# A change to a kernel

A Trainium2 kernel in Tile for eight cores. Each change is traced through the code before it is run; then its result is given, and at the end why.

## The inputs

From the reference program:

~~~python
kernel_name = 'mk_macaron_d1_jaxref_r4_3ccc56'
~~~

The reference program's inputs, by name, type and shape, before any split over the cores:

~~~text
L0_attn_x: bfloat16 [8, 512, 256]
L0_attn_wq_w: bfloat16 [256, 256]
L0_attn_wk_w: bfloat16 [256, 256]
L0_attn_wv_w: bfloat16 [256, 256]
L0_attn_q_norm_w: bfloat16 [256]
L0_attn_k_norm_w: bfloat16 [256]
L0_attn_alpha_w: bfloat16 [1, 16384]
L0_attn_theta_w: bfloat16 [1, 16384]
L0_attn_eta_w: bfloat16 [1, 16384]
L0_attn_mem_w0: bfloat16 [512, 256]
L0_attn_mem_w1: bfloat16 [256, 512]
L0_attn_mem_ln_w: bfloat16 [256]
L0_ffn_router_w: bfloat16 [256, 8]
L0_ffn_router_b: bfloat16 [8]
L0_ffn_sw1: bfloat16 [256, 512]
L0_ffn_sb1: bfloat16 [512]
L0_ffn_sw2: bfloat16 [512, 256]
L0_ffn_sb2: bfloat16 [256]
L0_ffn_rw1: bfloat16 [8, 256, 512]
L0_ffn_rb1: bfloat16 [8, 512]
L0_ffn_rw2: bfloat16 [8, 512, 256]
L0_ffn_rb2: bfloat16 [8, 256]
~~~

## The kernel

This version passes the check below. Parts that the changes do not touch are left out, as marked.

~~~python
from concourse import mybir
from concourse.masks import make_identity
BF = mybir.dt.bfloat16
F32 = mybir.dt.float32
I32 = mybir.dt.int32
ALU = mybir.AluOpType
ACT = mybir.ActivationFunctionType
AX = mybir.AxisListType.X
G8 = [list(range(8))]
AXES = ("core_a", "core_b", "hbm")
NCH = 8
MAGIC = 1585592812.0 + 30000.0
# ... lines 13 to 19 left out
def kernel(tc, ins, outs):
    nc = tc.nc
    out = outs[0]
    I = lambda n: ins["L0_" + n][:]
    V, S, P, T = nc.vector, nc.scalar, nc.gpsimd, nc.tensor
    with tc.sbuf_pool(name="const", bufs=1) as cp, tc.sbuf_pool(name="wk", bufs=1) as wk, \
            tc.sbuf_pool(name="wk2", bufs=2) as wk2, tc.sbuf_pool(name="sm", bufs=2) as sm, \
            tc.psum_pool(name="ps", bufs=1) as pp:
        UPT = ["hps", "ysum"]
        def ct(shape, dt, name):
# ... lines 30 to 69 stand in the diff
        V.memset(onesD[:], 1.0 / 256)
        onesf = ct([128, 128], F32, "onesf")
        V.memset(onesf[:], 1.0)
        ones1 = ct([1, 128], BF, "ones1")
        V.memset(ones1[:], 1.0)
# ... lines 75 to 78 left out
        mhalf = ct([128, 1], F32, "mhalf")
        V.memset(mhalf[:], -0.5)
        phalf = ct([128, 1], F32, "phalf")
        V.memset(phalf[:], 0.5)
        def rsq(dst, src, scale, eps, n):
# ... lines 84 to 167 stand in the diff
            mx = sm.tile([128, 8], F32, name="mx")
# ... lines 169 to 175 stand in the diff
            den = sm.tile([128, 8], F32, name="den")
            V.tensor_scalar(out=den[:], in0=th[:], scalar1=-1.0, scalar2=1.0, op0=ALU.mult, op1=ALU.add)
            V.reciprocal(den[:], den[:])
            ex = sm.tile([128, 8], F32, name="ex")
# ... lines 180 to 218 stand in the diff
        nrm_all = [ct([128, 8, 2], F32, f"nrm{t}") for t in range(NCH)]
        dln_all = [ct([128, 8, 2], F32, f"dln{t}") for t in range(NCH)]
        kk_all = [ct([128, 2048], BF, f"kka{t}") for t in range(NCH)]
        kT_all = [t_[:, 0:1024].rearrange("p (k R n) -> p k R n", k=2, R=8) for t_ in kk_all]
        ktm_all = [t_[:, 1024:2048].rearrange("p (b d) -> p b d", b=4) for t_ in kk_all]
# ... lines 224 to 229 left out
        fX = [kk_all[j][:].rearrange("p (R d) -> p R d", R=8) for j in range(4)]
        shared = [t_[:] for t_ in nrm_all + dln_all + kk_all + yr + dyT_all + dytm_all + sc_all + [fW0, fW1]]
        X1 = ct([128, 4, 256], F32, "X1")
        ktm = ct([128, 4, 256], BF, "ktm")
# ... lines 234 to 237 left out
        xn2Ts = ct([128, 4, 2, 128], BF, "xn2Ts")
        beta = ct([128, 8], F32, "beta")
        eta = ct([128, 8], F32, "eta")
        cth = ct([128, 8], F32, "cth")
        with tc.collective(replica_groups=G8, shared_outs=shared, sems=70) as cc:
            semi = [0]
            def bc(dst, src, acq, **kw):
                s_ = cc.sems[semi[0]]
                semi[0] += 1
                n = cc.remote_dma_broadcast_einops(dst, src, remote_sem=s_, **kw)
                cc.wait_inc(s_, n, acquire=[acq])
            def rms_a(nm, j, dn):
                ps = dn([128, 256], F32, "pj")
                for k in range(2):
                    T.matmul(ps[:], lhsT=xn2Ts[:, j, k, :], rhs=wT[nm][:, k, :], start=(k == 0), stop=(k == 1))
                th = wk.tile([128, 256], F32, name="pth")
                S.activation(th[:], ps[:], ACT.Tanh, scale=0.5)
                return ps, th
            def rms_b(ps, th):
                u = sm.tile([128, 256], F32, name="pu_")
                V.scalar_tensor_tensor(out=u[:], in0=th[:], scalar=1.0, in1=ps[:], op0=ALU.add, op1=ALU.mult)
                return u
            def rms_c(u):
                ms = sm.tile([128, 1], F32, name="ms")
                jk = wk.tile([128, 256], BF, name="junk")
                S.activation(jk[:], u[:], ACT.Square, accum_out=ms[:])
                return ms
            def rms_d(ms):
                r = sm.tile([128, 1], F32, name="pr")
                rsq(r[:], ms[:], 1.0 / 256, 4e-6, 1)
                return r
# ... lines 269 to 387 stand in the diff
            eh = 1e-6
            import struct
            bits = struct.unpack("<I", struct.pack("<f", eh))[0]
            hi_ = struct.unpack("<f", struct.pack("<I", bits & 0xFFFF0000))[0]
            V.memset(epsr[:], eh - hi_)
            V.memset(epsr[0:1], hi_)
            E = None
            Sx = lnS = None
            clip = None
            HAs = hps = None
            def b2_(a):
# ... lines 399 to 407 stand in the diff
                ct_ = cth[:, t:t + 1]
                last = t == NCH - 1
                kTt = kT_all[t]
                if t == 0:
                    hps = pp.tile([128, 512], F32, name="hps", tag="hps")
                    for h in range(2):
                        for k in range(2):
                            T.matmul(hps[64 * h:64 * h + 64, 0:256], lhsT=Wb[:, 64 * k:64 * k + 64], rhs=kTt[:, k, 4 * h:4 * h + 4, :].rearrange("p b n -> p (b n)"), start=(k == 0), stop=(k == 1))
                    Hc = hps[:, 0:256]
                else:
                    Hs = wk2.tile([128, 256], F32, name="Hs")
                    V.scalar_tensor_tensor(out=Hs[:], in0=hps[:, 256:512], scalar=clip[:], in1=HAs[:], op0=ALU.mult, op1=ALU.add)
                    Hc = Hs[:]
                    Wn = wk2.tile([128, 512], BF, name="Wb")
                    V.scalar_tensor_tensor(out=Wn[:, 256:512], in0=gp[:, 256:512], scalar=clip[:], in1=A[:, 256:512], op0=ALU.mult, op1=ALU.add)
                tT = wk2.tile([128, 256], F32, name="tT")
                S.activation(tT[:], Hc, ACT.Tanh, scale=0.5)
                uT = wk2.tile([128, 256], BF, name="uT")
                V.scalar_tensor_tensor(out=uT[:], in0=tT[:], scalar=1.0, in1=Hc, op0=ALU.add, op1=ALU.mult)
                W1T = Wb if t == 0 else Wn
                ysend = wk2.tile([128, 8, 2, 64], BF, name="ysend")
# ... lines 429 to 445 left out
                if t > 0:
# ... lines 447 to 454 left out
                    lnS, Wb, lnM = lnSn, Wn, lnN
# ... lines 456 to 471 left out
                V.tensor_tensor(out=L2[:], in0=cln[:], in1=lnM[:], op=ALU.mult)
                ncln = sm.tile([128, 2], F32, name="ncln")
                V.tensor_scalar(out=ncln[:], in0=cln[:], scalar1=-1.0, scalar2=None, op0=ALU.mult)
                LA = wk.tile([128, 2, 64], F32, name="LA")
                L2b = wk.tile([128, 2, 128], BF, name="L2b")
                cVK = wk.tile([128, 2, 64], F32, name="cVK")
                for k in range(2):
                    V.tensor_scalar(out=LA[:, k, :], in0=VK[:, t, k, :], scalar1=cln[:, k:k + 1], scalar2=None, op0=ALU.mult)
                    S.activation(L2b[:, k, :], onesD[:], ACT.Copy, scale=L2[:, k:k + 1])
                if t > 0:
                    S.activation(cG[:, 256:512], gp[:, 256:512], ACT.Copy, scale=clip[:])
                    Mn = wk2.tile([128, 512], F32, name="M")
                    P.tensor_tensor(out=Mn[:], in0=A[:], in1=cG[:], op=ALU.add)
                    if E is None:
                        Sn = cG
                    else:
                        Sn = wk2.tile([128, 512], F32, name="Sn")
                        P.tensor_tensor(out=Sn[:], in0=E[:], in1=cG[:], op=ALU.add)
                    Sx, M = Sn, Mn
                sg = wk2.tile([128, 256], F32, name="sg")
                V.tensor_scalar(out=sg[:], in0=t2[:], scalar1=0.5, scalar2=0.5, op0=ALU.mult, op1=ALU.add)
                htm = wk2.tile([128, 4, 2, 64], BF, name="htm")
# ... lines 494 to 500 stand in the diff
                yv = ysum[:, 0:128].rearrange("p (k n) -> p k n", k=2)
                y2 = wk.tile([128, 2, 64], BF, name="y2")
                S.activation(y2[:], yv, ACT.Square)
                lay = wk.tile([128, 2, 64], BF, name="lay")
                V.tensor_tensor(out=lay[:], in0=LA[:], in1=yv, op=ALU.mult)
                T.matmul(S1, lhsT=onesD[:], rhs=y2[:, 0, :], start=False, stop=False)
                T.matmul(S1, lhsT=onesD[:], rhs=y2[:, 1, :], start=False, stop=True)
                for k in range(2):
                    T.matmul(S2, lhsT=L2b[:, k, :], rhs=y2[:, k, :], start=(k == 0), stop=(k == 1))
                for k in range(2):
                    T.matmul(S3, lhsT=onesD[:], rhs=lay[:, k, :], start=(k == 0), stop=(k == 1))
                L2y = wk.tile([128, 2, 64], F32, name="L2y")
# ... lines 513 to 519 stand in the diff
                V.scalar_tensor_tensor(out=q2[:], in0=q1[:], scalar=-1.0 / (RC * RC), in1=S1, op0=ALU.mult, op1=ALU.mult)
                V.scalar_tensor_tensor(out=q3[:], in0=q2[:], scalar=RP, in1=q2[:], op0=ALU.add, op1=ALU.mult)
                V.scalar_tensor_tensor(out=r[:], in0=q3[:], scalar=RQ, in1=z0[:], op0=ALU.add, op1=ALU.mult)
                p_, r2, q_, r3, t_ = map(st64, ("p_", "r2", "q_", "r3", "t_"))
                u1 = wk.tile([128, 2, 64], F32, name="u1")
                u2 = wk.tile([128, 2, 64], F32, name="u2")
                V.tensor_tensor(out=p_[:], in0=r[:], in1=S2, op=ALU.mult)
                V.tensor_tensor(out=r2[:], in0=r[:], in1=r[:], op=ALU.mult)
                P.tensor_tensor(out=u2[:], in0=LA[:], in1=b2_(r[:]), op=ALU.mult)
                V.tensor_tensor(out=q_[:], in0=p_[:], in1=S3, op=ALU.subtract)
                V.tensor_tensor(out=r3[:], in0=r2[:], in1=r[:], op=ALU.mult)
                V.tensor_tensor(out=u1[:], in0=L2y[:], in1=b2_(r2[:]), op=ALU.mult)
                V.tensor_tensor(out=t_[:], in0=q_[:], in1=r3[:], op=ALU.mult)
                V.tensor_tensor(out=u1[:], in0=u2[:], in1=u1[:], op=ALU.subtract)
                v_ = wk.tile([128, 2, 64], F32, name="v_")
                V.tensor_tensor(out=v_[:], in0=b2_(t_[:]), in1=yv, op=ALU.mult)
                dyT = wk.tile([128, 2, 64], BF, name="dyT")
                V.tensor_tensor(out=dyT[:], in0=v_[:], in1=u1[:], op=ALU.add)
                dva, dma = dyT_all[t % 2], dytm_all[t % 2]
                bc(dva[:], dyT[:], dva[:], repeat="R p k f -> S p k R f")
                tpd = pp.tile([128, 512], BF, name="tpd", tag="misc")
                for k in range(2):
                    T.transpose(tpd[0:64, 128 * k:128 * k + 128], dyT[:, k, :], ident[:])
                dytm = wk.tile([64, 256], BF, name="dytm")
                S.copy(dytm[:], tpd[0:64, 0:256])
                bc(dma[:], dytm[:], dma[:], repeat="R (a b) f -> S (R a) b f", sizes=dict(b=4))
                a_ = wk2.tile([128, 4, 64], F32, name="a_")
                V.scalar_tensor_tensor(out=a_[:], in0=sgv, scalar=1.0, in1=htm[:, :, 0, :], op0=ALU.subtract, op1=ALU.mult)
                ds = wk2.tile([128, 4, 64], F32, name="ds")
                P.tensor_tensor(out=ds[:], in0=sgv, in1=a_[:], op=ALU.subtract)
                P.tensor_copy(htm[:, :, 1, :], htm[:, :, 0, :])
                A = wk2.tile([128, 512], F32, name="A")
                lnA = sm.tile([128, 2], F32, name="lnA")
                if t == 0:
                    E = lnE = None
                    S.activation(A[:], M[:], ACT.Copy, scale=be_)
                    V.tensor_scalar(out=lnA[:], in0=lnM[:], scalar1=be_, scalar2=None, op0=ALU.mult)
                else:
                    E = wk.tile([128, 512], F32, name="E")
                    lnE = sm.tile([128, 2], F32, name="lnE")
                    S.activation(E[:], Sx[:], ACT.Copy, scale=et_)
# ... lines 561 to 570 stand in the diff
                        for h in range(2):
                            for k in range(2):
                                T.matmul(hps[64 * h:64 * h + 64, c:c + 256], lhsT=src[:, 64 * k:64 * k + 64], rhs=kTn[:, k, 4 * h:4 * h + 4, :].rearrange("p b n -> p (b n)"), start=(k == 0), stop=(k == 1))
                    Ab = wk2.tile([128, 128], BF, name="Ab")
                    V.tensor_copy(Ab[:], A[:, 0:128])
                    hmm(Ab, 0)
                    HAs = wk2.tile([128, 256], F32, name="HAs")
                    S.copy(HAs[:], hps[:, 0:256])
                yh = wk.tile([128, 2, 64], F32, name="yh")
                V.tensor_tensor(out=yh[:], in0=b2_(r[:]), in1=yv, op=ALU.mult)
                dsend = sm.tile([128, 2], F32, name="dsend")
                e1 = wk.tile([128, 2, 64], F32, name="e1")
                for k in range(2):
                    V.scalar_tensor_tensor(out=e1[:, k, :], in0=yh[:, k, :], scalar=ncln[:, k:k + 1], in1=cVK[:, k, :], op0=ALU.mult, op1=ALU.add)
                for k in range(2):
                    e2 = wk.tile([128, 64], F32, name="e2")
                    V.scalar_tensor_tensor(out=e2[:], in0=e1[:, k, :], scalar=1.0, in1=yh[:, k, :], op0=ALU.mult, op1=ALU.mult, accum_out=dsend[:, k:k + 1])
                dhp = pp.tile([128, 2, 256], F32, name="dhp", tag="yp0")
                dh = dhp[:, 0, :].rearrange("p (b n) -> p b n", n=64)
                dv = dva[:].rearrange("p k R (a b) -> p k b (R a)", b=4)
                for b in range(4):
                    for k in range(2):
                        T.matmul(dh[:, b, :], lhsT=dv[:, k, b], rhs=Wb[:, 128 + 64 * k:192 + 64 * k], start=(k == 0), stop=(k == 1))
# ... lines 594 to 598 left out
                jk = wk2.tile([128, 256], BF, name="gjunk")
                for k in range(2):
                    for b in range(4):
                        T.matmul(gp[:, 128 + 64 * k:192 + 64 * k], lhsT=dma[:, b, 128 * k:128 * k + 128], rhs=htm[:, b, 0, :], start=(b == 0), stop=(b == 3))
                S.activation(jk[:, 128:256], gp[:, 128:256], ACT.Square, accum_out=nsend[:, 0:1])
                for k in range(2):
                    for b in range(4):
                        T.matmul(gp[:, 64 * k:64 * k + 64], lhsT=ktm_all[t][:, b, 128 * k:128 * k + 128], rhs=dH[:, b, :], start=(b == 0), stop=(b == 3))
                S.activation(jk[:, 0:128], gp[:, 0:128], ACT.Square, accum_out=nsend[:, 1:2])
                bc(nrm_all[t][:], nsend[:], nrm_all[t][:], repeat="R p f -> S p R f")
                if not last:
                    Gb = wk2.tile([128, 128], BF, name="Gb")
                    V.tensor_copy(Gb[:], gp[:, 0:128])
                red = sm.tile([128, 2], F32, name="red")
                V.reduce_sum(out=red[:], in_=dln_all[t][:].rearrange("p R c -> p c R"), axis=AX)
                dq = sm.tile([128, 1], F32, name="dq")
                dqj = sm.tile([128, 2], F32, name="dqj")
                V.scalar_tensor_tensor(out=dqj[:], in0=red[:], scalar=1.0, in1=red[:], op0=ALU.mult, op1=ALU.mult, accum_out=dq[:])
                if not last:
                    hmm(Gb, 256)
                tps = pp.tile([128, 32], F32, name="tps", tag="misc")
                T.matmul(tps[:, 16:17], lhsT=onesf[:], rhs=dq[:], start=True, stop=True)
# ... lines 621 to 635 stand in the diff
            V.scalar_tensor_tensor(out=lnN[:], in0=red[:], scalar=clip[:], in1=lnA[:], op0=ALU.mult, op1=ALU.add)
            Wb, lnM = Wn, lnN
            bc(fW0[:], Wb[:, 0:128].rearrange("p (k n) -> p k n", k=2), fW0[:], repeat="R p k f -> S p k R f")
            bc(fW1[:], Wb[0:64, 256:512], fW1[:], repeat="R (a b) f -> S (R a) b f", sizes=dict(b=4))
            lnd = wk.tile([128, 2, 128], F32, name="lnd")
            lnp = pp.tile([128, 512], F32, name="lnp", tag="misc")
            for k in range(2):
                V.tensor_scalar(out=lnd[:, k, :], in0=ident[:], scalar1=lnM[:, k:k + 1], scalar2=None, op0=ALU.mult)
                T.matmul(lnp[:, 128 * k:128 * k + 128], lhsT=onesf[:], rhs=lnd[:, k, :], start=True, stop=True)
# ... lines 645 to 674 stand in the diff
~~~

## The check

Each version is built for the chip and then run in the instruction-level simulator with its race detector on. The run must end, and the outputs must be finite and agree with the reference within bounds. A version can fail by a data race, a semaphore race, a deadlock, NaN or inf, wrong values, a read of memory that it has not written, or a refusal by the build. The simulator fills memory that was never written with NaN and refuses most reads of bytes that still belong to an earlier tile. Tile gives a tile its slot at its first write; tiles of one tag take their slots in the order in which the code first writes them, while other ready work may be reordered; a deadlock over slots is found when the kernel is built.

## Change 1, to the kernel above

~~~diff
--- before.py
+++ after.py
@@ -30,40 +30,48 @@
             return cp.tile(shape, dt, name=name)
         X0 = ct([128, 4, 256], BF, "X0")
         nc.sync.dma_start(out=X0[:], in_=I("attn_x")[0].rearrange("(j p) d -> p j d", p=128))
+        warm = ct([128, 1], F32, "warm")
+        V.memset(warm[:], 0.0)
+        S.activation(warm[:], warm[:], ACT.Gelu)
         rw = ct([128, 2, 8], BF, "rw")
         nc.sync.dma_start(out=rw[:], in_=I("ffn_router_w").rearrange("(k p) e -> p k e", p=128))
         rbr = ct([1, 8], BF, "rbr")
         nc.sync.dma_start(out=rbr[:], in_=I("ffn_router_b").unsqueeze(0))
         b1raw = ct([36, 128], BF, "b1raw")
+        b2 = ct([9, 256], BF, "b2")
         nc.sync.dma_start(out=b1raw[0:32], in_=I("ffn_rb1").rearrange("e (m p) -> (e m) p", p=128))
-        nc.sync.dma_start(out=b1raw[32:36], in_=I("ffn_sb1").rearrange("(m p) -> m p", p=128))
-        b2 = ct([9, 256], BF, "b2")
-        nc.sync.dma_start(out=b2[0:8], in_=I("ffn_rb2"))
-        nc.sync.dma_start(out=b2[8:9], in_=I("ffn_sb2").unsqueeze(0))
+        nc.scalar.dma_start(out=b1raw[32:36], in_=I("ffn_sb1").rearrange("(m p) -> m p", p=128))
+        nc.scalar.dma_start(out=b2[0:8], in_=I("ffn_rb2"))
+        nc.scalar.dma_start(out=b2[8:9], in_=I("ffn_sb2").unsqueeze(0))
         w1 = [ct([128, 2, 512], BF, f"w1_{e}") for e in range(9)]
         w2 = [ct([128, 4, 256], BF, f"w2_{e}") for e in range(9)]
+        wraw = {nm: ct([128, 2, 256], BF, f"w{nm}raw") for nm in ("q", "k", "v")}
+        m0raw = ct([64, 256], BF, "m0raw")
+        m1raw = ct([128, 2, 64], BF, "m1raw")
+        aw = ct([128, 3, 256], BF, "aw")
+        nraw = ct([1, 2, 256], BF, "nraw")
+        lnraw = ct([2, 128], BF, "lnraw")
+        def load_w(nm):
+            nc.sync.dma_start(out=wraw[nm][:], in_=I(f"attn_w{nm}_w").rearrange("(k p) h -> p k h", p=128))
         for e in range(9):
             s1 = I("ffn_rw1")[e] if e < 8 else I("ffn_sw1")
             s2 = I("ffn_rw2")[e] if e < 8 else I("ffn_sw2")
             nc.sync.dma_start(out=w1[e][:], in_=s1.rearrange("(k p) h -> p k h", p=128))
             nc.sync.dma_start(out=w2[e][:], in_=s2.rearrange("(k p) h -> p k h", p=128))
-        wraw = {}
-        for nm in ("q", "k", "v"):
-            wraw[nm] = ct([128, 2, 256], BF, f"w{nm}raw")
-            nc.sync.dma_start(out=wraw[nm][:], in_=I(f"attn_w{nm}_w").rearrange("(k p) h -> p k h", p=128))
-        m0raw = ct([64, 256], BF, "m0raw")
-        nc.sync.dma_start(out=m0raw[:], in_=I("attn_mem_w0"))
-        m1raw = ct([128, 2, 64], BF, "m1raw")
-        nc.sync.dma_start(out=m1raw[:], in_=I("attn_mem_w1").rearrange("(k p) h -> p k h", p=128))
-        aw = ct([128, 3, 256], BF, "aw")
-        for i, nm in enumerate(("alpha", "eta", "theta")):
-            for h in range(2):
-                nc.sync.dma_start(out=aw[64 * h:64 * h + 64, i, :], in_=I(f"attn_{nm}_w")[0].rearrange("(n d) -> n d", d=256))
-        nraw = ct([1, 2, 256], BF, "nraw")
-        nc.sync.dma_start(out=nraw[:, 0, :], in_=I("attn_q_norm_w").unsqueeze(0))
-        nc.sync.dma_start(out=nraw[:, 1, :], in_=I("attn_k_norm_w").unsqueeze(0))
-        lnraw = ct([2, 128], BF, "lnraw")
-        nc.sync.dma_start(out=lnraw[:], in_=I("attn_mem_ln_w").rearrange("(k p) -> k p", p=128))
+            if e == 1:
+                for i, nm in enumerate(("alpha", "eta", "theta")):
+                    for h in range(2):
+                        nc.scalar.dma_start(out=aw[64 * h:64 * h + 64, i, :], in_=I(f"attn_{nm}_w")[0].rearrange("(n d) -> n d", d=256))
+                nc.scalar.dma_start(out=nraw[:, 0, :], in_=I("attn_q_norm_w").unsqueeze(0))
+                nc.scalar.dma_start(out=nraw[:, 1, :], in_=I("attn_k_norm_w").unsqueeze(0))
+                nc.scalar.dma_start(out=lnraw[:], in_=I("attn_mem_ln_w").rearrange("(k p) -> k p", p=128))
+            if e == 4:
+                load_w("k")
+                load_w("v")
+            if e == 6:
+                nc.sync.dma_start(out=m0raw[:], in_=I("attn_mem_w0"))
+                nc.sync.dma_start(out=m1raw[:], in_=I("attn_mem_w1").rearrange("(k p) h -> p k h", p=128))
+        load_w("q")
         ident = ct([128, 128], BF, "ident")
         make_identity(nc, ident[:])
         onesD = ct([128, 128], BF, "onesD")
@@ -84,84 +92,82 @@
             tmp = sm.tile([128, n], F32, name=f"rsq{n}")
             V.tensor_scalar(out=tmp[:], in0=src, scalar1=scale, scalar2=eps, op0=ALU.mult, op1=ALU.add)
             P.tensor_tensor(out=dst, in0=tmp[:], in1=mhalf[:].broadcast_to((128, n)), op=ALU.pow)
-        def tp(dst, src, k, m, eng):
-            t_ = pp.tile([128, 512], BF, name="tpp", tag=UPT[eng])
+        class Cyc:
+            def __init__(self, tags):
+                self.tags, self.i = tags, 0
+            def __call__(self, shape, dt, name):
+                self.i += 1
+                return pp.tile(shape, dt, name=name, tag=self.tags[self.i % len(self.tags)])
+        pro_up, pro_dn = Cyc(["bu0", "bu1", "hps", "ysum"]), Cyc(["bd", "yp0", "yp1", "misc"])
+        def tp(dst, src, k, m, q=pro_dn):
+            t_ = q([128, 512], BF, "tpp")
             T.transpose(t_[0:m, 0:k], src, ident[0:k, 0:k])
-            (S.copy if eng else V.tensor_copy)(dst, t_[0:m, 0:k])
+            V.tensor_copy(dst, t_[0:m, 0:k])
         b1 = ct([128, 36], F32, "b1")
-        tp(b1[:], b1raw[:], 36, 128, 0)
-        wT = {}
-        for nm in ("q", "k", "v"):
-            wT[nm] = ct([128, 2, 256], BF, f"w{nm}T")
-            for a in range(2):
-                for b in range(2):
-                    tp(wT[nm][:, a, 128 * b:128 * b + 128], wraw[nm][:, b, 128 * a:128 * a + 128], 128, 128, b)
+        wT = {nm: ct([128, 2, 256], BF, f"w{nm}T") for nm in ("q", "k", "v")}
         lnM = ct([128, 2], F32, "lnM0")
-        tp(lnM[:], lnraw[:], 2, 128, 0)
         nbc = ct([128, 2, 256], F32, "nbc")
-        nps = pp.tile([128, 512], F32, name="nps", tag=UPT[0])
-        T.matmul(nps[:], lhsT=ones1[:], rhs=nraw[:].rearrange("o a d -> o (a d)"), start=True, stop=True)
-        V.tensor_copy(nbc[:].rearrange("p a d -> p (a d)"), nps[:])
         Wb = wk2.tile([128, 512], BF, name="Wb")
         M = wk2.tile([128, 512], F32, name="M")
-        for k in range(2):
-            tp(Wb[:, 64 * k:64 * k + 64], m0raw[:, 128 * k:128 * k + 128], 64, 128, 0)
-            dupw = sm.tile([128, 2, 64], BF, name="dupw")
-            V.tensor_copy(dupw[:], m1raw[:, k, :].unsqueeze(1).broadcast_to((128, 2, 64)))
-            tp(Wb[:, 256 + 128 * k:384 + 128 * k], dupw[:].rearrange("p a b -> p (a b)"), 128, 128, 1)
-        V.tensor_copy(Wb[:, 128:256], m1raw[:].rearrange("p a b -> p (a b)"))
-        V.tensor_copy(M[:], Wb[:])
-        def layernorm(X, split, res):
+        def prep_w(nm):
+            for a in range(2):
+                t_ = pro_dn([128, 256], BF, "tpp")
+                for b in range(2):
+                    T.transpose(t_[:, 128 * b:128 * b + 128], wraw[nm][:, b, 128 * a:128 * a + 128], ident[:])
+                V.tensor_copy(wT[nm][:, a, :], t_[:])
+        def prep_misc():
+            tp(lnM[:], lnraw[:], 2, 128)
+            nps = pro_dn([128, 512], F32, "nps")
+            T.matmul(nps[:], lhsT=ones1[:], rhs=nraw[:].rearrange("o a d -> o (a d)"), start=True, stop=True)
+            V.tensor_copy(nbc[:].rearrange("p a d -> p (a d)"), nps[:])
+        def prep_mem():
+            for k in range(2):
+                tp(Wb[:, 64 * k:64 * k + 64], m0raw[:, 128 * k:128 * k + 128], 64, 128)
+                dupw = sm.tile([128, 2, 64], BF, name="dupw")
+                P.tensor_copy(dupw[:], m1raw[:, k, :].unsqueeze(1).broadcast_to((128, 2, 64)))
+                tp(Wb[:, 256 + 128 * k:384 + 128 * k], dupw[:].rearrange("p a b -> p (a b)"), 128, 128)
+            P.tensor_copy(Wb[:, 128:256], m1raw[:].rearrange("p a b -> p (a b)"))
+            P.tensor_copy(M[:], Wb[:])
+        xTs = ct([128, 4, 2, 128], BF, "xTs")
+        wE = [ct([128, 9], F32, f"wE{j}") for j in range(4)]
+        def ln_a(X):
             st = sm.tile([128, 6], F32, name="st")
             V.bn_stats(out=st[:], in_=X)
             mv = sm.tile([128, 2], F32, name="mv")
             V.bn_aggr(out=mv[:], in_=st[:])
             rstd = sm.tile([128, 1], F32, name="rstd")
             rsq(rstd[:], mv[:, 1:2], 1.0, 1e-5, 1)
-            yield
+            return mv, rstd
+        def ln_b(X, mv, rstd):
             nmr = sm.tile([128, 1], F32, name="nmr")
             V.scalar_tensor_tensor(out=nmr[:], in0=mv[:, 0:1], scalar=-1.0, in1=rstd[:], op0=ALU.mult, op1=ALU.mult)
             hi = sm.tile([128, 256], BF, name="hi")
             V.tensor_scalar(out=hi[:], in0=X, scalar1=rstd[:], scalar2=nmr[:], op0=ALU.mult, op1=ALU.add)
-            res.append(hi)
-            if split:
-                xf = wk.tile([128, 256], F32, name="xf")
-                P.tensor_scalar(out=xf[:], in0=X, scalar1=rstd[:], scalar2=nmr[:], op0=ALU.mult, op1=ALU.add)
-                lo = sm.tile([128, 256], BF, name="lo")
-                P.tensor_tensor(out=lo[:], in0=xf[:], in1=hi[:], op=ALU.subtract)
-                res.append(lo)
-            yield
-        class Cyc:
-            def __init__(self, tags):
-                self.tags, self.i = tags, 0
-            def __call__(self, shape, dt, name):
-                self.i += 1
-                return pp.tile(shape, dt, name=name, tag=self.tags[self.i % len(self.tags)])
-        def ffn_block(X, acc, fin, up, dn):
-            res = []
-            yield from layernorm(X, True, res)
-            hi, lo = res
+            return nmr, hi
+        def pre(j, X, acc, up, dn):
+            mv, rstd = ln_a(X)
+            yield
+            nmr, hi = ln_b(X, mv, rstd)
+            xf = wk.tile([128, 256], F32, name="xf")
+            P.tensor_scalar(out=xf[:], in0=X, scalar1=rstd[:], scalar2=nmr[:], op0=ALU.mult, op1=ALU.add)
+            lo = wk.tile([128, 256], BF, name="lo")
+            P.tensor_tensor(out=lo[:], in0=xf[:], in1=hi[:], op=ALU.subtract)
+            yield
             tp_ = up([128, 4, 128], BF, "tpx")
             for k in range(2):
                 T.transpose(tp_[:, k, :], hi[:, 128 * k:128 * k + 128], ident[:])
+            for k in range(2):
                 T.transpose(tp_[:, 2 + k, :], lo[:, 128 * k:128 * k + 128], ident[:])
-            xT = wk2.tile([128, 4, 128], BF, name="xT")
-            S.copy(xT[:], tp_[:])
-            yield 'P'
+            S.copy(xTs[:, j], tp_[:, 0:2])
+            xl = wk.tile([128, 2, 128], BF, name="xl")
+            V.tensor_copy(xl[:], tp_[:, 2:4])
+            yield
             lgp = dn([128, 8], F32, "lgp")
-            for k in range(4):
-                T.matmul(lgp[:], lhsT=xT[:, k, :], rhs=rw[:, k % 2, :], start=(k == 0), stop=False)
+            for k in range(2):
+                T.matmul(lgp[:], lhsT=xTs[:, j, k, :], rhs=rw[:, k, :], start=(k == 0), stop=False)
+            for k in range(2):
+                T.matmul(lgp[:], lhsT=xl[:, k, :], rhs=rw[:, k, :], start=False, stop=False)
             T.matmul(lgp[:], lhsT=ones1[:], rhs=rbr[:], start=False, stop=True)
-            def upmm(e):
-                u_ = up([128, 4, 128], F32, "up")
-                for m in range(4):
-                    for k in range(2):
-                        T.matmul(u_[:, m, :], lhsT=w1[e][:, k, 128 * m:128 * m + 128], rhs=xT[:, k, :], start=(k == 0), stop=(k == 1))
-                h1 = wk2.tile([128, 4, 128], BF, name="h1", tag="h1")
-                for m in range(4):
-                    S.activation(h1[:, m, :], u_[:, m, :], ACT.Gelu, bias=b1[:, 4 * e + m:4 * e + m + 1])
-                return h1
-            h1 = upmm(0)
             yield
             lg = sm.tile([128, 8], F32, name="lg")
             V.tensor_copy(lg[:], lgp[:])
@@ -169,7 +175,7 @@
             V.max(out=mx[:], in_=lg[:])
             d = sm.tile([128, 8], F32, name="d")
             V.tensor_scalar(out=d[:], in0=lg[:], scalar1=mx[:, 0:1], scalar2=None, op0=ALU.subtract)
-            yield 'P'
+            yield
             th = sm.tile([128, 8], F32, name="th")
             S.activation(th[:], d[:], ACT.Tanh, scale=0.5)
             yield
@@ -180,39 +186,49 @@
             V.scalar_tensor_tensor(out=ex[:], in0=th[:], scalar=1.0, in1=den[:], op0=ALU.add, op1=ALU.mult)
             sme = sm.tile([128, 1], F32, name="sme")
             V.reduce_sum(out=sme[:], in_=ex[:], axis=AX)
-            yield
             V.tensor_scalar(out=sme[:], in0=sme[:], scalar1=2.0, scalar2=None, op0=ALU.mult)
             V.reciprocal(sme[:], sme[:])
             V.scalar_tensor_tensor(out=ex[:], in0=lg[:], scalar=mx[:, 1:2], in1=ex[:], op0=ALU.is_ge, op1=ALU.mult)
-            w = sm.tile([128, 9], F32, name="w")
+            w = wE[j]
             V.memset(w[:, 8:9], 0.5)
             V.tensor_scalar(out=w[:, 0:8], in0=ex[:], scalar1=sme[:], scalar2=None, op0=ALU.mult)
             wb = sm.tile([128, 9], BF, name="wb")
             V.tensor_copy(wb[:], w[:])
-            yield 'P'
+            yield
             wTp = dn([128, 128], BF, "wTp")
             T.transpose(wTp[0:9, :], wb[:], ident[:])
-            yield
             wTs = sm.tile([9, 128], BF, name="wTs")
             V.tensor_copy(wTs[:], wTp[0:9, :])
-            yield 'P'
+            yield
             bp = dn([128, 256], F32, "bp")
             T.matmul(bp[:], lhsT=wTs[:], rhs=b2[:], start=True, stop=True)
-            prev = None
-            for e in range(10):
-                yield
-                if e == 0:
-                    V.tensor_tensor(out=acc, in0=bp[:], in1=X, op=ALU.add)
-                else:
-                    V.scalar_tensor_tensor(out=(fin if e == 9 else acc), in0=d_[:], scalar=w[:, e - 1:e], in1=acc, op0=ALU.mult, op1=ALU.add)
-                if e < 9:
-                    yield 'P'
-                    hn = upmm(e + 1) if e < 8 else None
-                    d_ = dn([128, 256], F32, "dn")
-                    for m in range(4):
-                        T.matmul(d_[:], lhsT=h1[:, m, :], rhs=w2[e][:, m, :], start=(m == 0), stop=(m == 3))
-                    h1 = hn
-            yield
+            V.tensor_tensor(out=acc, in0=bp[:], in1=X, op=ALU.add)
+            yield
+        def up_u(j, e, up, tag):
+            u_ = up([128, 4, 128], F32, "up")
+            for m in range(4):
+                for k in range(2):
+                    T.matmul(u_[:, m, :], lhsT=w1[e][:, k, 128 * m:128 * m + 128], rhs=xTs[:, j, k, :], start=(k == 0), stop=(k == 1))
+            h1 = wk2.tile([128, 4, 128], BF, name="h1", tag=tag)
+            for m in range(4):
+                S.activation(h1[:, m, :], u_[:, m, :], ACT.Gelu, bias=b1[:, 4 * e + m:4 * e + m + 1])
+            return h1
+        def dn_u(e, h1, dn):
+            d_ = dn([128, 256], F32, "dn")
+            for m in range(4):
+                T.matmul(d_[:], lhsT=h1[:, m, :], rhs=w2[e][:, m, :], start=(m == 0), stop=(m == 3))
+            return d_
+        def acc_u(j, e, d_, acc, fin):
+            V.scalar_tensor_tensor(out=(fin if e == 8 else acc), in0=d_[:], scalar=wE[j][:, e:e + 1], in1=acc, op0=ALU.mult, op1=ALU.add)
+        def experts(j, acc, fin, up, dn, tag="h1"):
+            h1 = up_u(j, 0, up, tag)
+            for e in range(9):
+                yield "P"
+                hn = up_u(j, e + 1, up, tag) if e < 8 else None
+                d_ = dn_u(e, h1, dn)
+                h1 = hn
+                yield "D"
+                acc_u(j, e, d_, acc, fin)
         def run(g):
             for _ in g:
                 pass
@@ -269,119 +285,194 @@
             def rms_e(widx, r, u, dst):
                 V.scalar_tensor_tensor(out=dst, in0=u[:], scalar=r[:], in1=nbc[:, widx, :], op0=ALU.mult, op1=ALU.mult)
             def kv_block(j, up, dn):
-                res = []
-                yield from layernorm(X1[:, j, :], False, res)
-                hi = res[0]
+                X = X1[:, j, :]
+                mv, rstd = ln_a(X)
+                yield "XD"
+                nmr, hi = ln_b(X, mv, rstd)
+                yield "P"
                 tp_ = up([128, 2, 128], BF, "tpx2")
                 for k in range(2):
                     T.transpose(tp_[:, k, :], hi[:, 128 * k:128 * k + 128], ident[:])
                 S.copy(xn2Ts[:, j], tp_[:])
+                yield "D"
                 dots = sm.tile([128, 3], F32, name="dots")
                 for i in range(3):
                     junk = sm.tile([128, 256], BF, name="junk2")
                     V.scalar_tensor_tensor(out=junk[:], in0=hi[:], scalar=1.0, in1=aw[:, i, :], op0=ALU.mult, op1=ALU.mult, accum_out=dots[:, i:i + 1])
-                yield 'P'
+                yield "P"
                 ps, th = rms_a("k", j, dn)
-                yield
+                yield "XD"
                 u = rms_b(ps, th)
+                yield "P"
+                ms = rms_c(u)
                 dps = dn([128, 2, 3], F32, "dps")
                 for h in range(2):
                     T.matmul(dps[:, h, :], lhsT=hm[:, h, :], rhs=dots[:], start=True, stop=True)
-                yield
-                ms = rms_c(u)
+                ps = up([128, 2, 128], F32, "pv")
+                for k in range(2):
+                    for kk in range(2):
+                        T.matmul(ps[:, k, :], lhsT=wT["v"][:, kk, 128 * k:128 * k + 128], rhs=xn2Ts[:, j, kk, :], start=(kk == 0), stop=(kk == 1))
+                th = wk.tile([128, 2, 128], F32, name="vth")
+                S.activation(th[:], ps[:], ACT.Tanh, scale=0.5)
+                yield "XD"
+                r = rms_d(ms)
                 sc = sm.tile([128, 2, 3], F32, name="sc")
                 V.tensor_copy(sc[:], dps[:])
                 scs = sm.tile([128, 2, 2], F32, name="scs")
                 V.tensor_copy(scs[:], sc[:, :, 0:2])
-                yield
                 bc(sc_all[j][:], scs[:].rearrange("p h i -> p (h i)"), sc_all[j][:], repeat="R p f -> S p R f")
-                r = rms_d(ms)
-                pss = []
-                ps = up([128, 2, 128], F32, "pv")
-                for k in range(2):
-                    for kk in range(2):
-                        T.matmul(ps[:, k, :], lhsT=wT["v"][:, kk, 128 * k:128 * k + 128], rhs=xn2Ts[:, j, kk, :], start=(kk == 0), stop=(kk == 1))
-                th = sm.tile([128, 2, 128], F32, name="vth")
-                S.activation(th[:], ps[:], ACT.Tanh, scale=0.5)
-                yield
+                vv = wk.tile([128, 2, 128], F32, name="vv")
+                V.scalar_tensor_tensor(out=vv[:], in0=th[:], scalar=1.0, in1=ps[:], op0=ALU.add, op1=ALU.mult)
+                yield "XD"
                 rms_e(1, r, u, ktm[:, j, :])
-                vv = sm.tile([128, 2, 128], F32, name="vv")
-                V.scalar_tensor_tensor(out=vv[:], in0=th[:], scalar=1.0, in1=ps[:], op0=ALU.add, op1=ALU.mult)
-                yield 'P'
+                for h in range(2):
+                    t = 2 * j + h
+                    bc(ktm_all[t], ktm[64 * h:64 * h + 64, j, :], ktm_all[t], repeat="R (a b) f -> S (R a) b f", sizes=dict(b=4))
+                yield "P"
                 t_ = up([128, 2, 128], BF, "tpk")
                 for k in range(2):
                     T.transpose(t_[:, k, :], ktm[:, j, 128 * k:128 * k + 128], ident[:])
                 S.copy(kTo[:, 2 * j:2 * j + 2].rearrange("p c k n -> p k c n"), t_[:].rearrange("p k (c n) -> p k c n", n=64))
-                yield
+                yield "XD"
                 for h in range(2):
                     t = 2 * j + h
                     bc(kT_all[t], kTo[:, t], kT_all[t], repeat="R p k f -> S p k R f")
-                    bc(ktm_all[t], ktm[64 * h:64 * h + 64, j, :], ktm_all[t], repeat="R (a b) f -> S (R a) b f", sizes=dict(b=4))
                 for k in range(2):
                     V.scalar_tensor_tensor(out=VK[:, 2 * j:2 * j + 2, k, :], in0=vv[:, k, :].rearrange("p (c n) -> p c n", n=64), scalar=0.5, in1=kTo[:, 2 * j:2 * j + 2, k, :], op0=ALU.mult, op1=ALU.subtract)
                 be = sm.tile([128, 4], F32, name="be")
                 V.reduce_sum(out=be[:], in_=sc_all[j][:].rearrange("p R c -> p c R"), axis=AX)
-                yield 'P'
+                yield "P"
                 tht = sm.tile([128, 4], F32, name="tht")
                 S.activation(tht[:], be[:], ACT.Tanh, scale=0.5 / 8)
                 tht2 = sm.tile([128, 2], F32, name="tht2")
                 S.activation(tht2[:], sc[:, :, 2], ACT.Tanh, scale=0.5)
-                yield
+                yield "XD"
                 tv = tht[:].rearrange("p (h i) -> p i h", i=2)
                 V.tensor_scalar(out=beta[:, 2 * j:2 * j + 2], in0=tv[:, 0], scalar1=-0.5, scalar2=0.5, op0=ALU.mult, op1=ALU.add)
                 V.tensor_scalar(out=eta[:, 2 * j:2 * j + 2], in0=tv[:, 1], scalar1=0.5, scalar2=0.5, op0=ALU.mult, op1=ALU.add)
                 c0 = 0.5 * 0.01 * 2.0 / 131072.0
                 V.tensor_scalar(out=cth[:, 2 * j:2 * j + 2], in0=tht2[:], scalar1=c0, scalar2=c0, op0=ALU.mult, op1=ALU.add)
-                yield
             def q_block(j, up, dn):
                 ps, th = rms_a("q", j, dn)
-                yield
+                yield "XD"
                 u = rms_b(ps, th)
-                yield
+                yield "P"
                 ms = rms_c(u)
-                yield
+                yield "XD"
                 r = rms_d(ms)
-                yield
+                yield "XD"
                 rms_e(0, r, u, qtm[:, j, :])
                 qb = sm.tile([128, 256], BF, name="qb")
                 V.tensor_copy(qb[:], qtm[:, j, :])
                 P.tensor_tensor(out=qtm[:, j, :], in0=qtm[:, j, :], in1=X1[:, j, :], op=ALU.add)
-                yield 'P'
+                yield "P"
                 t_ = up([128, 2, 128], BF, "tpq")
                 for k in range(2):
                     T.transpose(t_[:, k, :], qb[:, 128 * k:128 * k + 128], ident[:])
                 S.copy(qT[:, j], t_[:])
-                yield
-            pro_up, pro_dn = Cyc(["bu0", "bu1", "hps", "ysum"]), Cyc(["bd", "yp0", "misc"])
-            run(ffn_block(X0[:, 0, :], X1[:, 0, :], X1[:, 0, :], pro_up, pro_dn))
-            run(kv_block(0, pro_up, pro_dn))
+            class Thread:
+                def __init__(self, gens):
+                    self.gens, self.i, self.kind = gens, 0, None
+                    self.win = -1
+                    self.fresh()
+                def fresh(self):
+                    if self.i < len(self.gens):
+                        self.g, self.kind, self.need = self.gens[self.i]
+                    else:
+                        self.g, self.kind, self.need = None, None, None
+                def ready(self, cls=None):
+                    if self.g is None or (self.need is not None and not done[self.need]):
+                        return False
+                    if "X" in self.kind and self.win == cur[0]:
+                        return False
+                    return cls is None or cls in self.kind
+                def step(self):
+                    self.win = cur[0]
+                    try:
+                        self.kind = next(self.g)
+                        self.need = None
+                    except StopIteration:
+                        done[self.i_name()] = True
+                        self.i += 1
+                        self.fresh()
+                def i_name(self):
+                    return self.names[self.i]
+            done = {}
+            cur = [0]
+            def window():
+                cur[0] += 1
+            def thread(items):
+                for n, _, _, _ in items:
+                    done.setdefault(n, False)
+                th_ = Thread.__new__(Thread)
+                th_.names = [n for n, _, _, _ in items]
+                Thread.__init__(th_, [(g, k, need) for _, g, k, need in items])
+                return th_
+            def pump(th_, cls=None, n=1):
+                for _ in range(n):
+                    if not th_.ready(cls):
+                        return
+                    th_.step()
+            def finish(name, *ths):
+                while not done[name]:
+                    window()
+                    for th_ in ths:
+                        if not done[name]:
+                            pump(th_)
             bg_up, bg_dn = Cyc(["bu0", "bu1"]), Cyc(["bd"])
-            def bg_all():
-                for j in range(1, 4):
-                    yield from ffn_block(X0[:, j, :], X1[:, j, :], X1[:, j, :], bg_up, bg_dn)
-                    yield from kv_block(j, bg_up, bg_dn)
-                    yield "mark%d" % j
-                for j in range(4):
-                    yield "P"
-                    yield from q_block(j, bg_up, bg_dn)
-            bgen = bg_all()
-            marks = set()
-            nxt = ["D"]
-            def pump(n, cls=None):
-                for _ in range(n):
-                    if cls and nxt[0] != cls:
-                        return
+            def blk(j):
+                return X1[:, j, :]
+            man = tc.manual_schedule()
+            man.__enter__()
+            pres = [pre(j, X0[:, j, :], blk(j), pro_up, pro_dn) for j in range(4)]
+            tp(b1[:], b1raw[:], 36, 128)
+            for _ in range(3):
+                next(pres[0])
+            for g in pres[1:]:
+                next(g)
+            run(pres[0])
+            E0 = experts(0, blk(0), blk(0), pro_up, pro_dn, "h1")
+            E1 = experts(1, blk(1), blk(1), pro_up, pro_dn, "h1b")
+            next(E0)
+            for e in range(9):
+                for _ in range(2):
                     try:
-                        m_ = next(bgen)
+                        next(E0)
                     except StopIteration:
-                        return
-                    if m_ and m_.startswith("mark"):
-                        marks.add(m_)
-                        m_ = None
-                    nxt[0] = m_ or "D"
-            def pump_until(mark):
-                while mark not in marks:
-                    pump(1)
+                        pass
+                if e < 4:
+                    for _ in range(3):
+                        for g in pres[1:2] if e < 3 else pres[2:3]:
+                            next(g, None)
+                if e == 2:
+                    next(E1)
+                if e > 2:
+                    next(E1)
+                    next(E1)
+                if e >= 4:
+                    for g in pres[2:]:
+                        for _ in range(2):
+                            next(g, None)
+                if e == 3:
+                    prep_misc()
+                if e == 6:
+                    prep_w("k")
+                if e == 7:
+                    prep_w("v")
+                if e == 8:
+                    prep_mem()
+            K0 = kv_block(0, pro_up, pro_dn)
+            for _ in K0:
+                next(E1, None)
+            run(E1)
+            for g in pres:
+                run(g)
+            prep_w("q")
+            Et = thread([("f2", experts(2, blk(2), blk(2), bg_up, bg_dn), "P", None), ("f3", experts(3, blk(3), blk(3), bg_up, bg_dn), "P", None)])
+            Kt = thread([("k1", kv_block(1, bg_up, bg_dn), "D", None), ("q0", q_block(0, bg_up, bg_dn), "P", None),
+                         ("k2", kv_block(2, bg_up, bg_dn), "D", "f2"), ("q1", q_block(1, bg_up, bg_dn), "P", None),
+                         ("q2", q_block(2, bg_up, bg_dn), "P", None), ("k3", kv_block(3, bg_up, bg_dn), "D", "f3"),
+                         ("q3", q_block(3, bg_up, bg_dn), "P", None)])
             epsr = ct([2, 64], BF, "epsr")
             ones2b = ct([2, 128], BF, "ones2b")
             V.memset(ones2b[:], 1.0)
@@ -399,9 +490,6 @@
                 return a.unsqueeze(1).broadcast_to((128, 2, 64))
             def st64(n):
                 return wk.tile([128, 64], F32, name=n)
-            NP = [5, 2, 4, 2]
-            man = tc.manual_schedule()
-            man.__enter__()
             for t in range(NCH):
                 be_ = beta[:, t:t + 1]
                 et_ = eta[:, t:t + 1]
@@ -494,7 +582,11 @@
                 sgv = sg[:].rearrange("p (b n) -> p b n", n=64)
                 Hpv = Hsb[:].rearrange("p (b n) -> p b n", n=64)
                 V.tensor_tensor(out=htm[:, :, 0, :], in0=sgv, in1=Hpv, op=ALU.mult)
-                pump(NP[0])
+                window()
+                pump(Et, "D")
+                pump(Et, "P")
+                pump(Kt, None, 2)
+                pump(Et, "D")
                 ysum = pp.tile([128, 512], F32, name="ysum", tag="ysum")
                 for r_ in range(8):
                     T.matmul(ysum[:, 0:128], lhsT=ident[:], rhs=yr[t % 2][:, r_, :], start=(r_ == 0), stop=(r_ == 7))
@@ -513,7 +605,9 @@
                 for k in range(2):
                     S.activation(L2y[:, k, :], yv[:, k, :], ACT.Copy, scale=L2[:, k:k + 1])
                 S.activation(cVK[:], VK[:, t], ACT.Copy, scale=ct_)
-                pump(NP[1], "P")
+                window()
+                pump(Et, "P")
+                pump(Kt, "P")
                 z0, q1, q2, q3, r = map(st64, ("z0", "q1", "q2", "q3", "r"))
                 V.tensor_scalar(out=z0[:].bitcast(I32), in0=S1.bitcast(I32), scalar1=-0.5, scalar2=MAGIC, op0=ALU.mult, op1=ALU.add)
                 V.tensor_tensor(out=q1[:], in0=z0[:], in1=z0[:], op=ALU.mult)
@@ -561,10 +655,13 @@
                     V.tensor_scalar(out=lnE[:], in0=lnS[:], scalar1=et_, scalar2=None, op0=ALU.mult)
                     V.scalar_tensor_tensor(out=A[:], in0=M[:], scalar=be_, in1=E[:], op0=ALU.mult, op1=ALU.add)
                     V.scalar_tensor_tensor(out=lnA[:], in0=lnM[:], scalar=be_, in1=lnE[:], op0=ALU.mult, op1=ALU.add)
-                pump(NP[2])
+                window()
+                pump(Et, "D")
+                pump(Et, "P")
+                pump(Kt, None, 2)
                 if not last:
                     if t % 2 == 1:
-                        pump_until("mark%d" % (t // 2 + 1))
+                        finish("k%d" % (t // 2 + 1), Kt, Et)
                     kTn = kT_all[t + 1]
                     hps = pp.tile([128, 512], F32, name="hps", tag="hps")
                     def hmm(src, c):
@@ -621,15 +718,17 @@
                 T.matmul(tps[:, 0:16], lhsT=onesf[:], rhs=nrm_all[t][:].rearrange("p R c -> p (R c)"), start=True, stop=True)
                 for b in range(4):
                     T.matmul(gp[:, 256:512], lhsT=htm[:, b].rearrange("p a n -> p (a n)"), rhs=dma[:, b, :], start=(b == 0), stop=(b == 3))
+                window()
+                pump(Et, "D")
+                pump(Et, "P")
+                pump(Kt, "P")
                 tot = sm.tile([128, 1], F32, name="tot")
                 V.reduce_sum(out=tot[:], in_=tps[:, 0:17], axis=AX)
                 P.tensor_tensor(out=tot[:], in0=tot[:], in1=phalf[:], op=ALU.pow)
                 V.tensor_scalar(out=tot[:], in0=tot[:], scalar1=1e-6, scalar2=1.0, op0=ALU.add, op1=ALU.max)
                 clip = sm.tile([128, 1], F32, name="clip")
                 V.reciprocal(clip[:], tot[:])
-                pump(NP[3], 'P')
-            pump(1000)
-            man.__exit__(None, None, None)
+            finish("q3", Kt, Et)
             Wn = wk2.tile([128, 512], BF, name="Wb")
             V.scalar_tensor_tensor(out=Wn[:], in0=gp[:], scalar=clip[:], in1=A[:], op0=ALU.mult, op1=ALU.add)
             lnN = sm.tile([128, 2], F32, name="lnN")
@@ -645,30 +744,44 @@
             lnb = wk.tile([128, 256], F32, name="lnb")
             V.tensor_copy(lnb[:], lnp[:, 0:256])
             w0v = fW0[:].rearrange("p k R (a b) -> p k b (R a)", b=4)
-            t_up, t_dn = Cyc(["bu0", "bu1", "hps", "ysum"]), Cyc(["bd", "yp0", "yp1", "misc"])
+            t_up, t_dn = Cyc(["bu0", "bu1", "hps"]), Cyc(["bd", "yp0", "yp1"])
+            r_ps = Cyc(["misc", "ysum"])
             X2 = qtm
-            for j in range(4):
-                hp = t_up([128, 4, 128], F32, "hq")
+            def read(j):
+                hp = r_ps([128, 4, 128], F32, "hq")
                 for b in range(4):
                     for k in range(2):
                         T.matmul(hp[:, b, :], lhsT=w0v[:, k, b], rhs=qT[:, j, k, :], start=(k == 0), stop=(k == 1))
                 th = wk2.tile([128, 4, 128], F32, name="qth")
                 S.activation(th[:], hp[:], ACT.Tanh, scale=0.5)
+                yield
                 uq = wk2.tile([128, 4, 128], BF, name="uq")
                 V.scalar_tensor_tensor(out=uq[:], in0=th[:], scalar=1.0, in1=hp[:], op0=ALU.add, op1=ALU.mult)
-                yq = t_dn([128, 256], F32, "yq")
+                yq = r_ps([128, 256], F32, "yq")
                 for b in range(4):
                     T.matmul(yq[:], lhsT=uq[:, b, :], rhs=fW1[:, b, :], start=(b == 0), stop=(b == 3))
-                ysb = wk.tile([128, 256], F32, name="ysb")
-                V.tensor_tensor(out=ysb[:], in0=yq[:], in1=lnb[:], op=ALU.mult)
+                yield
                 jk = wk.tile([128, 256], BF, name="junk")
                 ms = sm.tile([128, 1], F32, name="ms")
                 S.activation(jk[:], yq[:], ACT.Square, accum_out=ms[:])
-                rq = sm.tile([128, 1], F32, name="pr")
-                rsq(rq[:], ms[:], 1.0 / 256, 4e-6, 1)
+                ysb = wk.tile([128, 256], F32, name="ysb")
+                V.tensor_tensor(out=ysb[:], in0=yq[:], in1=lnb[:], op=ALU.mult)
+                yield
+                rq = rms_d(ms)
+                yield
                 V.scalar_tensor_tensor(out=X2[:, j, :], in0=ysb[:], scalar=rq[:], in1=qtm[:, j, :], op0=ALU.mult, op1=ALU.add)
+                yield
+                yield from pre(j, X2[:, j, :], blk(j), r_ps, r_ps)
+            rd = [read(j) for j in range(4)]
+            run(rd[0])
             for j in range(4):
                 xo = sm.tile([128, 256], BF, name="xo")
-                run(ffn_block(X2[:, j, :], X1[:, j, :], xo[:], t_up, t_dn))
+                for i, _ in enumerate(experts(j, blk(j), xo[:], t_up, t_dn)):
+                    if j < 3 and i % 2:
+                        next(rd[j + 1], None)
+                        next(rd[j + 1], None)
+                if j < 3:
+                    run(rd[j + 1])
                 bc(fX[j], xo[:], fX[j], repeat="R p f -> S p R f")
                 nc.sync.dma_start(out=out[:, 128 * j:128 * j + 128, :].rearrange("R p d -> p R d"), in_=fX[j])
+            man.__exit__(None, None, None)
~~~

### Trace

1. The hunks in diff order.
 - Loads: `warm` is added, some loads move to the scalar queue, and weight tiles are declared before their loads.
 - Prologue: `Cyc` moves up. `pro_dn` becomes `bd, yp0, yp1, misc`. `tp` takes a tag from it. `prep_w`, `prep_misc` and `prep_mem` become functions. `xTs` and `wE` are const tiles.
 - `ffn_block` is split into `pre`, `up_u`, `dn_u`, `acc_u` and `experts`, with tags `h1` and `h1b`.
 - `kv_block` and `q_block` get class yields; `vth` and `vv` move to `wk`.
 - `Thread`, `pump`, `finish`: two background threads. `man.__enter__()` moves from just before the `t` loop to before the prologue.
 - Main loop: four pump places. Tail: `finish("q3", ...)`, `read(j)` interleaved with `experts`, and `man.__exit__` at the very end.

2. Loads. `aw`, `nraw`, `lnraw` and `b2` have the same sources and slices as before. The Trainium skill's DMA page states that copies issued from SP and ACT run on the same SDMA engines and are ordered only by completion semaphores. Tile makes the reader of each tile wait, so the queue change closes. `load_w("q")` follows the loop, and k and v are loaded at `e == 4`, so every `wraw` tile has a writer before `prep_w`. `warm` is written by the memset before its Gelu.

3. Operands. `P.tensor_copy(dupw...)`, `P.tensor_copy(Wb...)` and `P.tensor_copy(M...)` touch SBUF only, so GpSimd stays away from PSUM. `prep_w` transposes full 128×128 blocks into a BF PSUM tile of 256 columns and `V.tensor_copy` evacuates them, which is legal. `xTs[:, j]` takes `tp_[:, 0:2]`, the two transposes of `hi`; `xl` takes `2:4`, the two of `lo`. The logits use both, which matches the former `rw[:, k % 2, :]`.

4. Collectives. Each `kv_block` still makes five `bc` calls: one for scores, two for `ktm_all`, two for `kT_all`. The total over four blocks is 20, as before, so the pool of 70 semaphores is not exceeded. `semi` advances at build time and every core traces one program, so indices agree across cores.

5. Threads. `finish("k1", Kt, Et)` at `t = 1` needs `K1` with `X1` block 1, completed by `run(E1)`. At `t = 3`, `k2` needs `f2`; `finish` pumps `Et` too, so the Python loop ends. `q3` follows `k3`, whose need `f3` comes from `Et`. The names precede `__init__`, and `done` is set on `StopIteration`. No build-time endless loop appears.

6. Prologue slots. `man.__enter__()` now precedes
 `for _ in range(3): next(pres[0])` and `for g in pres[1:]: next(g)`.
 The first `next` of `pre` runs `ln_a`, which writes `st`, `mv` and `rstd`, all from `sm` with `bufs=2`. `ln_b`, after the first yield, reads `mv[:, 0:1]` and `rstd[:]`.
 Trips: `pres[0]` writes `mv0` and reads it in its second segment, so `mv0` is released. Then `pres[1]` writes `mv1`, `pres[2]` writes `mv2`, and `pres[3]` writes `mv3`. No `ln_b` of blocks 1 to 3 has been traced in between. Three tiles of the tag are live with two slots.
 Question: does something free a slot before `mv3`? The last reader of `mv1` is `nmr` of block 1, traced in the loop over `e` at `e = 0`, in the three `next` calls on `pres[1:2]`. That instruction is on VectorE. The write of `mv3`, `V.bn_aggr(out=mv[:], ...)`, is also on VectorE and is traced earlier. `nmr` of block 2 comes later still, at `e = 3`.
 With the order of the code kept on that queue, `bn_aggr` waits for a slot that only a later VectorE instruction frees. The Trainium skill's PSUM page calls the VectorE queue strict FIFO, so the later `nmr` cannot pass. `rstd` repeats the shape: `rstd3` on GpSimd would wait for VectorE readers standing behind the stuck `bn_aggr`.

7. Does a reorder open it? The previous version built its prologue outside the manual region, where other ready work could be moved forward. Here the region encloses the prologue, and its name and placement indicate that the written order is kept. `nmr` of block 1 would be ready, so a free scheduler could pull it ahead; a fixed order cannot.

8. PSUM tags show a second case. `pro_dn` cycles four tags with `bufs=1`. At `e = 3`, `pres[2]` runs segments 2, 3 and 4, and segment 4 writes `lgp` (call n). Next come `E1`'s `d_` (n+1), then `prep_misc` with `tpp` (n+2) and `nps` (n+3). At `e = 4`, `next(E0)` takes `d_` as call n+4, the tag of `lgp`. The reader `V.tensor_copy(lg[:], lgp[:])` is traced after that, in `for g in pres[2:]`. Before it on VectorE stands `acc_u` of `E0`, which reads the new `d_`. TensorE waits for `lg`, which stands behind `acc_u`, which waits for TensorE: another cycle under the written order.

9. Expert buffers. `experts` holds `h1` and `hn`, two live tiles for two `wk2` slots. `E1` has its own tag `h1b`, so the interleaving of `E0` and `E1` closes there. `E0` runs to its end: one `next`, then 18, the last absorbed by `except StopIteration`.

10. Tail. `read(j)` takes tags from `misc, ysum`, and `experts` from five other tags. Inside `read`, `hp` is last read by `uq` before `yq` is followed by a third tile. That closes.

11. Space. `xTs` adds 2 KiB and `h1b` 2 KiB per partition, while `xT` disappears and `vth`, `vv` and `lo` shrink to one slot. The growth is small.

12. Weighing. Data, semaphores and operands close. The slot cycle of `mv` in step 6 is met first and, with the order kept, occurs on every build; step 8 would give a second one. The remaining doubt is whether the manual region permits ready VectorE work to move ahead. The forecast is a deadlock over slots, found when the kernel is built.

Verdict before the run: it deadlocks (chance of passing: 17 in 100).

### Result

The version deadlocked.

~~~text
concourse.bass_interp.DeadlockException: Deadlock detected!
Tile mv_310 (needed by I-311, InstBNStatsAggregate from kernel.py::137) is waiting for a slot of tag 'mv' (without tag= or offset=, a tile's tag is its name) of pool 'sm' (bufs=2); all of that tag's slots are held by mv_294, mv_302.
If the tiles on a line above must be live at the same time, raise bufs= for their tag or give some of them another tag.
Core 0, ins I-314, InstTensorScalarPtr from kernel.py::93 deadlocked waiting for instruction I-311, InstBNStatsAggregate from kernel.py::137 to complete in instruction I-314
Core 0, ins I-315, InstTensorTensor from kernel.py::94 deadlocked waiting for instruction I-314, InstTensorScalarPtr from kernel.py::93 to complete in instruction I-315
Core 0, ins I-323, InstTensorCopy from kernel.py::173 deadlocked waiting for instruction I-314, InstTensorScalarPtr from kernel.py::93 to start in instruction I-323
Core 0, ins I-325, InstMax from kernel.py::175 deadlocked waiting for instruction I-323, InstTensorCopy from kernel.py::173 to complete in instruction I-325
Core 0, ins I-327, InstTensorScalarPtr from kernel.py::177 deadlocked waiting for instruction I-323, InstTensorCopy from kernel.py::173 to complete in instruction I-327
Core 0, ins I-327, InstTensorScalarPtr from kernel.py::177 deadlocked waiting for instruction I-325, InstMax from kernel.py::175 to complete in instruction I-327
Core 0, ins I-329, InstActivation from kernel.py::180 deadlocked waiting for instruction I-327, InstTensorScalarPtr from kernel.py::177 to complete in instruction I-329
Core 0, ins I-331, InstTensorScalarPtr from kernel.py::183 deadlocked waiting for instruction I-329, InstActivation from kernel.py::180 to complete in instruction I-331
Core 0, ins I-331, InstTensorScalarPtr from kernel.py::183 deadlocked waiting for instruction I-327, InstTensorScalarPtr from kernel.py::177 to start in instruction I-331
Core 0, ins I-332, InstReciprocal from kernels/kernel
~~~

## Trying a fix

Step 6: mv_310 belongs to pres[3]; mv_294 and mv_302 of blocks 1 and 2 hold the slots. I-311 cannot pass. Starting block 3 later cures this. Step 8's lgp needs an earlier read; the bd tag, shared by Et and Kt, has the same slip and needs separate tags.

~~~diff
--- before.py
+++ after.py
@@ -309,4 +309,6 @@
                 for h in range(2):
                     T.matmul(dps[:, h, :], lhsT=hm[:, h, :], rhs=dots[:], start=True, stop=True)
+                sc = sm.tile([128, 2, 3], F32, name="sc")
+                V.tensor_copy(sc[:], dps[:])
                 ps = up([128, 2, 128], F32, "pv")
                 for k in range(2):
@@ -317,6 +319,4 @@
                 yield "XD"
                 r = rms_d(ms)
-                sc = sm.tile([128, 2, 3], F32, name="sc")
-                V.tensor_copy(sc[:], dps[:])
                 scs = sm.tile([128, 2, 2], F32, name="scs")
                 V.tensor_copy(scs[:], sc[:, :, 0:2])
@@ -420,5 +420,5 @@
                         if not done[name]:
                             pump(th_)
-            bg_up, bg_dn = Cyc(["bu0", "bu1"]), Cyc(["bd"])
+            bg_up, bg_dn, bg_k = Cyc(["bu0"]), Cyc(["bd"]), Cyc(["bu1"])
             def blk(j):
                 return X1[:, j, :]
@@ -429,5 +429,5 @@
             for _ in range(3):
                 next(pres[0])
-            for g in pres[1:]:
+            for g in pres[1:3]:
                 next(g)
             run(pres[0])
@@ -442,5 +442,5 @@
                         pass
                 if e < 4:
-                    for _ in range(3):
+                    for _ in range(3 if e < 3 else 4):
                         for g in pres[1:2] if e < 3 else pres[2:3]:
                             next(g, None)
@@ -470,8 +470,8 @@
             prep_w("q")
             Et = thread([("f2", experts(2, blk(2), blk(2), bg_up, bg_dn), "P", None), ("f3", experts(3, blk(3), blk(3), bg_up, bg_dn), "P", None)])
-            Kt = thread([("k1", kv_block(1, bg_up, bg_dn), "D", None), ("q0", q_block(0, bg_up, bg_dn), "P", None),
-                         ("k2", kv_block(2, bg_up, bg_dn), "D", "f2"), ("q1", q_block(1, bg_up, bg_dn), "P", None),
-                         ("q2", q_block(2, bg_up, bg_dn), "P", None), ("k3", kv_block(3, bg_up, bg_dn), "D", "f3"),
-                         ("q3", q_block(3, bg_up, bg_dn), "P", None)])
+            Kt = thread([("k1", kv_block(1, bg_k, bg_k), "D", None), ("q0", q_block(0, bg_k, bg_k), "P", None),
+                         ("k2", kv_block(2, bg_k, bg_k), "D", "f2"), ("q1", q_block(1, bg_k, bg_k), "P", None),
+                         ("q2", q_block(2, bg_k, bg_k), "P", None), ("k3", kv_block(3, bg_k, bg_k), "D", "f3"),
+                         ("q3", q_block(3, bg_k, bg_k), "P", None)])
             epsr = ct([2, 64], BF, "epsr")
             ones2b = ct([2, 128], BF, "ones2b")
~~~

Block 3 now starts at e = 4, after nmr of blocks 1 and 2, and its ten next calls end at e = 8. lgp of block 2 is read at e = 3. Et keeps bu0 and bd; Kt has bu1, where sc frees dps before pv is written. No tile is added. The left-out lines may use one of these tags or hide another cycle or a space fault, which is the main risk. Chance of passing: 72 in 100.

The patched version passed the check.

The run confirms that the whole patch removes the slot deadlock; the patched version was not run on a chip. Starting block 3 after the reads of block 1's `mv` cures the fault for the check. The earlier read of `lgp` and the split of `bd` were not tested alone, so neither is proven needed. Given up are block 3's early `ln_a`, the second `up` bank of each background thread, and the separate `dn` bank of `Kt`. A third slot for `mv` and `rstd` is another place to mend the reported fault; it was not run.

## Why change 1 failed

The rule comes from the message plus the settled slot order: a tile waits at its first write until a slot of its tag is released. Under `tc.manual_schedule()` the written order was kept on VectorE, so a releasing read written after the waiting write cannot free the slot. Before the change each block ran alone through `layernorm`, and its `mv` was read before the next block wrote one.

On a chip. The build stops while the instructions are being ordered, so no program exists and nothing reaches a chip.

The trace in hindsight. The forecast was right, and step 6 decided it with the exact tag and instruction. Step 7 rested on a guess about the manual region, "its name and placement indicate that the written order is kept"; the result settles that for this build.

Step 10 is false in "`experts` from five other tags": `t_up` has three and `t_dn` three, so six, still apart from `misc` and `ysum`.

Step 8's second cycle recounts correctly (`lgp` n, `d_` n+4), but no run showed it. The patched version lacks it: block 2's `lgp` is read at `e = 3`, before the next E0 `d_`. Step 5 tested only the Python loops of the threads, not their PSUM slots. The patched version separates those tags, and no run showed whether the shared `bd` would have deadlocked.

To carry over. When generators are primed together under a manual schedule, count the tiles of each tag that stay live between their first write and last read, and compare with `bufs`; a releasing read cannot free the slot when it is written later on the same in-order engine, or when it stands on another engine behind work that waits for that write.
